# A change to a kernel

A Trainium2 kernel in raw Bass. Each change is traced through the code before it is run; then its result is given, and at the end why.

## The inputs

The reference program's inputs, by name, type and shape:

~~~text
L0_attn_x: float32 [8, 1024, 128]
L0_attn_cos: float32 [256, 128]
L0_attn_sin: float32 [256, 128]
L0_attn_Wq: float32 [128, 1024]
L0_attn_Wk: float32 [128, 3072]
L0_attn_Wv: float32 [128, 3072]
L0_attn_Wb: float32 [128, 24]
L0_attn_Wa: float32 [128, 8]
L0_attn_A_log: float32 [8]
L0_attn_dt_bias: float32 [8]
L0_attn_conv_q: float32 [1024, 4]
L0_attn_conv_k: float32 [3072, 4]
L0_attn_conv_v: float32 [3072, 4]
L0_attn_Wg: float32 [128, 1024]
L0_attn_rms_weight: float32 [128]
L0_attn_Wo: float32 [1024, 128]
L0_ffn_centroids: float32 [8, 128]
L0_ffn_Wp: float32 [128, 128]
L0_ffn_bp: float32 [128]
L0_ffn_W1: float32 [8, 128, 512]
L0_ffn_b1: float32 [8, 512]
L0_ffn_W2: float32 [8, 512, 128]
L0_ffn_b2: float32 [8, 128]
~~~

## The kernel

This version passes the check below. Parts that the changes do not touch are left out, as marked.

~~~python
from contextlib import ExitStack
import concourse.bass as bass
from concourse import mybir
ALU = mybir.AluOpType
ACT = mybir.ActivationFunctionType
AX = mybir.AxisListType
F32 = mybir.dt.float32
P = 128
NB, NT = 8, 1024
NHEAD = 8
NHH = 3
TAPS = 4
HALO = TAPS - 1
CT = 32
R = CT * NHH
NSC = NB * NT // P
CPS = P // CT
NCH = NSC * CPS
TILES = NHEAD * (1 + 2 * NHH)
BK = CT
NBK = R // BK
SLOTS = 14
assert SLOTS * CPS == TILES
LH = 4
STEPS = 8
# ... lines 26 to 31 stand in the diff
EPS_RMS = 1e-5
EPS_LN = 1e-5
NE, FF = 8, 512
FC = NE * FF // P
FT = 512
FQ = FT // P
MAX_NORM = 0.95
def need(eng, sem, value):
    if isinstance(value, int) and value <= 0:
        return
    eng.wait_ge(sem, value)
def known(value, low, high):
    return not isinstance(value, int) or low <= value < high
def over(ap, shape, axis):
    return ap.unsqueeze(axis).broadcast_to(shape)
def tile_of(m):
    nv = NHH * NHEAD
    if m < nv:
        return "v", m % NHH, m // NHH
# ... lines 51 to 54 left out
def attn_consts():
# ... lines 56 to 59 left out
    after = (k[:, None] > tok[None, :]).astype(np.float32)
    upto = (k[:, None] <= tok[None, :]).astype(np.float32)
    j, i = row[:R, None], row[None, :R]
    earlier = np.zeros((R, P), np.float32)
# ... lines 64 to 81 left out
C_ID, C_AFTER, C_UPTO, C_EARLY, C_FIRST = 0, P, 2 * P, 3 * P, 4 * P
# ... lines 83 to 87 left out
C_LOWER = C_KEEP + NSC
C_ALL = C_LOWER + NE * NE
def attention_part(nc, x, Wq, Wk, Wv, Wb, Wa, A_log, dt_bias, conv_q, conv_k, conv_v, Wg, rms_weight, Wo,
                   consts, x1):
    ctx = ExitStack()
    with ctx:
        def sb(name, shape):
            return ctx.enter_context(nc.sbuf_tensor(name, shape, F32))
        def pb(name, shape):
            return ctx.enter_context(nc.psum_tensor(name, shape, F32))
        def sem(name):
            return ctx.enter_context(nc.semaphore(name))
# ... lines 100 to 105 stand in the diff
        upto = C[R:P, C_UPTO:C_UPTO + P]
        earlier = C[0:R, C_EARLY:C_EARLY + P]
        first = C[0:R, C_FIRST:C_FIRST + BK]
        merge = [C[0:R, C_MERGE + BK * m:C_MERGE + BK * m + BK] for m in range(2)]
        unit = C[0:R, C_UNIT:C_UNIT + BK]
        perm = C[:, C_PERM:C_PERM + P]
        sign = C[:, C_SIGN:C_SIGN + 1]
        WQ = sb("WQ", [P, NHEAD, P])
        WK = sb("WK", [P, NHH * NHEAD, P])
        WV = sb("WV", [P, NHH * NHEAD, P])
# ... lines 116 to 118 left out
        CWK = sb("CWK", [P, NHH * NHEAD, TAPS])
        CWV = sb("CWV", [P, NHH * NHEAD, TAPS])
# ... lines 121 to 124 left out
        BETA = sb("BETA", [P, NCH, NHEAD])
        TAIL = sb("TAIL", [P, NCH, NHEAD])
        HEADD = sb("HEADD", [P, NCH, NHEAD])
        WHOLE = sb("WHOLE", [P, NCH, NHEAD])
        G = TAIL
        pctx = ExitStack()
        with pctx:
            def psb(name, shape):
                return pctx.enter_context(nc.sbuf_tensor(name, shape, F32))
            XL = psb("XL", [P, 2, 4, P])
            XLT = psb("XLT", [P, 2, 4 * P])
            RAW = psb("RAW", [P, 2, 16, CT])
            WALL = psb("WALL", [P, 4, CT])
            AEXP = psb("AEXP", [P, NHEAD])
            DTB = psb("DTB", [P, NHEAD])
            Y = psb("Y", [P, NCH, NHEAD])
# ... lines 141 to 151 stand in the diff
            NLOAD = NB * NT // 512
            flat = lambda t: t[:, :, :].rearrange("p a b -> p (a b)")
            NW = 19
            with nc.Block() as block:
                @block.sync
                def _(sp):
                    sp.dma_start(C[:, :], consts).then_inc(w_in, 16)
                    sp.wait_ge(wz, 1)
                    for g in range(4):
                        if g < NHH:
                            sp.dma_start(WALL[:, g, 0:NHEAD], Wb[:, g * NHEAD:(g + 1) * NHEAD]).then_inc(w_in, 16)
                        sp.dma_start(WALL[:, g, NHEAD:2 * NHEAD], Wa).then_inc(w_in, 16)
                    sp.dma_start(AEXP[:, :], A_log.partition_broadcast(P)).then_inc(w_in, 16)
                    sp.dma_start(DTB[:, :], dt_bias.partition_broadcast(P)).then_inc(w_in, 16)
                    for u in range(2):
                        sp.dma_start(XL[:, u], xf[512 * u:512 * (u + 1)].rearrange("(q p) d -> p q d", p=P)).then_inc(xl_in[u], 16)
                    sp.dma_start(WQ[:, :, :], Wq.rearrange("d (h c) -> d h c", c=P)).then_inc(w_in, 16)
                    sp.dma_start(WK[:, :, :], Wk.rearrange("d (h c) -> d h c", c=P)).then_inc(w_in, 16)
                    sp.dma_start(WV[:, :, :], Wv.rearrange("d (h c) -> d h c", c=P)).then_inc(w_in, 16)
                    sp.dma_start(WG[:, :], Wg).then_inc(w_in, 16)
                    sp.dma_start(WO[:, :, :], Wo.rearrange("(h e) d -> e h d", e=P)).then_inc(w_in, 16)
                    sp.dma_start(CWQ[:, :, :], conv_q.rearrange("(h c) t -> c h t", c=P)).then_inc(w_in, 16)
                    sp.dma_start(CWK[:, :, :], conv_k.rearrange("(h c) t -> c h t", c=P)).then_inc(w_in, 16)
                    sp.dma_start(CWV[:, :, :], conv_v.rearrange("(h c) t -> c h t", c=P)).then_inc(w_in, 16)
                    sp.dma_start(rms[:, :], rms_weight.unsqueeze(1)).then_inc(w_in, 16)
                    with sp.Fori(1, NLOAD // 2) as t:
# ... lines 178 to 189 stand in the diff
                    with pe.Fori(0, NLOAD // 2) as t:
                        for b in range(2):
                            n = 2 * t + b
                            pe.wait_ge(xl_in[b], 16 * (t + 1))
                            for q in range(4):
# ... lines 195 to 199 left out
                    pe.wait_ge(wz, 4)
                    pe.wait_ge(tv, 15)
                    for k in range(3 * NPC):
                        lhs = (upto, after, ones[R:P, :])[k % 3]
                        m = R if k % 3 == 1 else P
                        piece = flat(G)[R:P, PIECE * (k // 3):PIECE * (k // 3) + PIECE]
                        if k >= 2:
                            pe.wait_ge(tab_sb, k - 1)
                        pe.matmul(PTB[0:m, k % 2, 0:PIECE], lhs, piece, start=True, stop=True).then_inc(tab_ps, 1)
                    pe.wait_ge(prep, 5)
                    for k in range(3 * NPC, 4 * NPC):
# ... lines 211 to 216 stand in the diff
                    act.activation(AEXP[:, :], AEXP[:, :], ACT.Exp).then_inc(ta, 1)
                    with act.Fori(0, NLOAD // 2) as t:
                        for b in range(2):
                            n = 2 * t + b
                            act.wait_ge(xlt_ps, n + 1)
                            act.activation(XLT[:, b], PXT[:, b], ACT.Copy).then_inc(xlt_sb, 1)
                            act.wait_ge(raw_sb, n + 1)
                            act.activation(BETA[:, bass.ds(n * 16, 16), :], RAW[:, b, :, 0:NHEAD], ACT.Tanh, scale=0.5).then_inc(bt_sb, 1)
                    act.wait_ge(tv, 1)
                    act.activation(flat(U_), flat(U_), ACT.Exp, scale=-1.0).then_inc(ta, 1)
                    for k in range(3 * NPC):
                        to = (HEADD, TAIL, WHOLE)[k % 3]
                        m = R if k % 3 == 1 else P
                        act.wait_ge(tab_ps, k + 1)
                        act.activation(flat(to)[0:m, PIECE * (k // 3):PIECE * (k // 3) + PIECE], PTB[0:m, k % 2, 0:PIECE], ACT.Exp).then_inc(tab_sb, 1)
# ... lines 232 to 237 stand in the diff
                    with dve.Fori(0, NLOAD // 2) as t:
                        for b in range(2):
                            n = 2 * t + b
                            dve.wait_ge(raw_ps, n + 1)
                            dve.wait_ge(bt_sb, n)
                            dve.transpose(RAW[:, b].rearrange("p a b -> p (a b)"), PRW[:, b]).then_inc(raw_sb, 1)
                            dve.wait_ge(raw_sb, n + 1)
                            dve.tensor_tensor(Y[:, bass.ds(n * 16, 16), :], RAW[:, b, :, NHEAD:2 * NHEAD],
                                              over(DTB[:, :], [P, 16, NHEAD], 1), ALU.add).then_inc(aw_sb, 1)
                    y, u, z, z2, g = flat(Y), flat(U_), flat(Z), flat(Z2), flat(G)
# ... lines 248 to 269 left out
                    dve.tensor_tensor(G[:, :, :], G[:, :, :], over(AEXP[:, :], [P, NCH, NHEAD], 1), ALU.mult).then_inc(tv, 1)
# ... lines 271 to 274 left out
                    dve.tensor_scalar(flat(BETA), flat(BETA), 1.0, None, ALU.add).then_inc(prep, 1)
                    dve.tensor_scalar(WO[:, :, :], WO[:, :, :], rms[:, 0:1], None, ALU.mult)
                    dve.wait_ge(prep, 5)
                    dve.wait_ge(tab_sb, 4 * NPC)
                    dve.tensor_scalar(flat(HEADD), flat(HEADD), sign, None, ALU.mult)
                    dve.tensor_tensor(flat(TAIL)[0:R], flat(TAIL)[0:R], flat(BETA)[0:R], ALU.mult).then_inc(prep, 1)
# ... lines 281 to 283 left out
        XT = sb("XT", [P, 2, HALO + P])
        KQ = sb("KQ", [P, 2, NHEAD, CPS, P])
        VT = sb("VT", [P, 2, NHEAD, CPS, R])
        RING = 7
        CY = sb("CY", [P, RING, P])
        SSR = sb("SSR", [P, CPS, NHEAD])
        SSE = sb("SSE", [P, NHEAD])
        QSE = sb("QSE", [P, CPS, 2])
        RT = sb("RT", [P, NHEAD])
# ... lines 293 to 300 stand in the diff
        UQ = sb("UQ", [P, CPS, NHEAD, CT])
        KD = sb("KD", [R, CPS, NHEAD, P])
        VP = sb("VP", [P, 2, NHEAD, P])
        Y1 = sb("Y1", [R, NHEAD, BK])
        Y2 = sb("Y2", [R, NHEAD, BK])
# ... lines 306 to 314 left out
        S = sb("S", [P, NHEAD, P])
        GSIL = sb("GSIL", [P, CPS, 2, P])
        OSB = sb("OSB", [P, CPS, 2, P])
# ... lines 318 to 320 left out
        OG = sb("OG", [P, CPS, 2, P])
# ... lines 322 to 328 left out
        PP = pb("PP", [P, 3, 512])
        PI = pb("PI", [P, 512])
        PB = pb("PB", [P, 512])
        PA = pb("PA", [P, LH, P])
        PK = pb("PK", [P, NHEAD, P])
# ... lines 334 to 350 stand in the diff
                             "diag_sb", "join_ps", "join_sb"))
        ks_ps, b_sb, z_ps, z_sb, o_ps, o_sb, s_ps, s_sb = (sem(n) for n in (
            "ks_ps", "b_sb", "z_ps", "z_sb", "o_ps", "ao_sb", "s_ps", "s_sb"))
        gate_ps, gsil_sb, sso_sb, fa_sb, fb_sb, og_sb, ogt_ps, ogt_sb, wo_ps, y_sb, st_sb, mv_sb, rs_sb, x1_sb = (
            sem(n) for n in ("gate_ps", "gsil_sb", "sso_sb", "fa_sb", "fb_sb", "og_sb", "ogt_ps", "ogt_sb",
                             "wo_ps", "y_sb", "st_sb", "mv_sb", "rs_sb", "x1_sb"))
        READY = 9 + CPS * NHEAD
        def all_steps(eng, program):
            for i in range(2):
                for c in range(CPS):
                    program(i, i, c)
            with eng.Fori(1, NSC // 2) as t:
                for half in range(2):
                    for c in range(CPS):
                        program(2 * t + half, half, c)
            for i in range(NSC, NSC + 2):
                for c in range(CPS):
                    program(i, i % 2, c)
        def lagged(i, half, m):
            return (i - 1, 1 - half, m + TILES) if m < 0 else (i, half, m)
        def taps_of(m):
            kind, hh, h = tile_of(m)
            return {"q": CWQ[:, h], "k": CWK[:, hh * NHEAD + h], "v": CWV[:, hh * NHEAD + h]}[kind]
# ... lines 374 to 377 left out
        def when(i, c):
            n = 4 * i + c
            ahead, prep, invn, run = n, n - 4, n - 5, n - 6
            return ahead, prep, invn, run, *(known(w, 0, NCH) for w in (ahead, prep, invn, run))
        with nc.Block() as block:
            @block.sync
            def _(sp):
                def rows(i):
                    return xf[bass.ds(i * P, P)] if not isinstance(i, int) else xf[i * P:(i + 1) * P]
# ... lines 387 to 392 stand in the diff
                    if c == 1 and known(i - 2, 0, NSC):
                        need(sp, y_sb, i - 2)
                        sp.dma_start(XRES[:, half], rows(i - 2)).then_inc(xres_in[half], 16)
                    if c == 3 and known(i - 2, 0, NSC):
                        sp.wait_ge(x1_sb, i - 1)
                        sp.dma_start(out_rows(i - 2), X1[:, half]).then_inc(x1_out[half], 16)
                sp.dma_start(XR[:, 0], rows(0)).then_inc(xr_in[0], 16)
                all_steps(sp, program)
                for b in range(2):
                    sp.wait_ge(x1_out[b], 16 * (NSC // 2))
            @block.tensor
            def _(pe):
                def transpose_x(i, half):
                    pe.wait_ge(xr_in[half], 16 * ((i + 2 - half) // 2) if isinstance(i, int) else 8 * (i + 2 - half))
                    pe.transpose(PB[:, 0:P], XR[:, half], ident).then_inc(xt_ps, 1)
                def project(i, half, m):
                    kind, hh, h = tile_of(m)
# ... lines 410 to 420 stand in the diff
                    else:
                        pe.wait_ge(inv_sb, STEPS * w + k)
                    pe.sem_inc(begun, 1)
                    base, term, _ = stage_bufs(k)
# ... lines 425 to 432 left out
                def old_state(l, run, rs, rc):
                    need(pe, s_sb, 2 * run - 1 + l)
                    if l == 0:
                        if isinstance(run, int):
                            need(pe, o_sb, run)
                        need(pe, vp_sb, min(2 * run + 3, 2 * NCH) if isinstance(run, int) else 2 * run + 3)
                    else:
                        pe.wait_ge(b_sb, 2 * run + 1)
                    for h in heads[l]:
                        mm = pe.matmul(PA[:, h % LH], KQ[:, rs, h, rc], S[:, h], start=True, stop=True)
# ... lines 443 to 450 stand in the diff
                        need(pe, vp_sb, 2 * prep)
                    for h in heads[l]:
                        mm = pe.transpose(PK[:, h], KQ[:, sc, h, c], ident)
                    mm.then_inc(kr_ps, 1)
                def gram(l, c, sc, prep):
                    pe.wait_ge(kd_sb, 2 * prep + l + 1)
                    for h in heads[l]:
                        kq = KQ[:, sc, h, c]
                        mm = pe.matmul(PK[0:R, h], kq[:, 0:R], kq, start=True, stop=True)
                    mm.then_inc(kk_ps, 1)
                def solve(l, run, prep, do_prep):
                    pe.wait_ge(join_sb, 3 * run + 3)
                    pe.wait_ge(b_sb, 2 * run + 2)
                    if l == 1:
                        if do_prep:
                            pe.wait_ge(u_sb, 2 * prep + 1)
                        need(pe, s_sb, 2 * run - 1)
# ... lines 468 to 476 left out
                def new_state(l, run, rc, prep, do_prep):
                    if do_prep:
                        pe.wait_ge(u_sb, 2 * prep + l + 1)
# ... lines 480 to 483 left out
                def rows_v(l, c, sc, prep, run, do_run):
# ... lines 485 to 488 left out
                    else:
                        pe.wait_ge(u_sb, 2 * prep + 1)
                        if do_run:
                            pe.wait_ge(s_sb, 2 * run + 1)
# ... lines 493 to 495 left out
                def side_bank_free(i, c, run, do_run):
                    if c == 3 and known(i - 2, 0, NSC):
                        pe.wait_ge(y_sb, i - 1)
                    if c == 0 and known(i - 2, 0, NSC):
                        pe.wait_ge(gsil_sb, 2 * (i - 1))
                    if c == 0 and known(i, 1, NSC + 1):
                        pe.wait_ge(xt_sb, 2 * i + 2)
                    need(pe, join_sb, min(3 * run, 3 * NCH) if isinstance(run, int) else 3 * run)
                def program(i, half, c):
                    ahead, prep, invn, run, do_ahead, do_prep, do_inv, do_run = when(i, c)
                    sc = 1 - half
                    rc, rs = (c - 2) % 4, (half if c < 2 else 1 - half)
                    par = c % 2
                    out_now = c == 2 and known(i - 2, 0, NSC)
                    gate_now = c == 3 and known(i - 1, 0, NSC)
                    next_x = c == 3 and known(i + 1, 1, NSC)
# ... lines 512 to 535 stand in the diff
                                mm = pe.matmul(join[hi, h], U[:, par, h, hi], X3[:, h], start=True, stop=True)
                            mm.then_inc(join_ps, 1)
                        if k == 4 and do_run:
                            pe.wait_ge(join_sb, 3 * run + 1)
                            pe.sem_inc(begun, 1)
# ... lines 541 to 544 left out
                        if k == 6 and do_run:
# ... lines 546 to 550 left out
                        if k in (7, 9) and do_prep:
                            gram(k // 9, c, sc, prep)
                        if k in (8, 9) and do_run:
                            solve(k - 8, run, prep, do_prep)
                        if k == 11 and do_run:
                            read_out(run, rc)
                        if k in (11, 12) and do_run:
                            new_state(k - 11, run, rc, prep, do_prep)
                        if k in (12, 13) and do_prep:
                            rows_v(k - 12, c, sc, prep, run, do_run)
                        if k in (8, 10) and out_now:
                            l = (k - 8) // 2
                            if l == 0:
                                need(pe, join_sb, 3 * run + 3 if do_run else 0)
                                if not do_run:
                                    side_bank_free(i, c, run, do_run)
# ... lines 567 to 569 left out
                            for h in range(LH):
                                mm = pe.transpose(quad[:, h], OG[:, 2 * l + h // 2, h % 2], ident)
                            mm.then_inc(ogt_ps, 1)
                        if k in (8, 10) and gate_now:
                            l = (k - 8) // 2
# ... lines 575 to 582 stand in the diff
                                pe.wait_ge(gsil_sb, 2 * (i - 1) + 1)
                            wg = WG[:, :].rearrange("p (g j d) -> p g j d", g=2, j=LH)
                            for cc in range(2):
                                t0 = HALO + CT * (2 * l + cc)
                                for j in range(LH):
                                    mm = pe.matmul(quad[CT * j:CT * j + CT, 2 * cc:2 * cc + 2], XT[:, 1 - half, t0:t0 + CT], wg[:, :, j], start=True, stop=True)
                            mm.then_inc(gate_ps, 1)
                        if k == 12 and out_now:
                            pe.wait_ge(ogt_sb, 2 * (i - 1))
                            for h in range(NHEAD):
                                mm = pe.matmul(PB[:, 0:P], OGT[:, h], WO[:, h], start=(h == 0), stop=(h == NHEAD - 1))
                            mm.then_inc(wo_ps, 1)
                        if k == 12 and next_x:
# ... lines 596 to 603 stand in the diff
            @block.scalar
            def _(act):
                def program(i, half, c):
                    ahead, prep, invn, run, do_ahead, do_prep, do_inv, do_run = when(i, c)
                    rc, par = (c - 2) % 4, c % 2
# ... lines 609 to 621 stand in the diff
                            need(act, qse_sb, i - 1)
                            for h in heads[l]:
                                op = act.activation(EM[:, h], PK[:, h], ACT.Square, accum_out=SSR[:, c, h:h + 1])
                            op.then_inc(ssr_sb, 1)
                        if k in (0, 1) and out_now:
# ... lines 627 to 632 left out
                        if k == 2 and do_run:
                            act.wait_ge(join_ps, 3 * run + 1)
                            act.activation(GA[BK:2 * BK, :, 0:BK], join[BK:2 * BK, :, 0:BK], ACT.Copy, scale=-1.0)
                            act.activation(GA[2 * BK:R], join[2 * BK:R], ACT.Copy, scale=-1.0).then_inc(join_sb, 1)
                        if k == 4 and do_run:
                            act.wait_ge(join_ps, 3 * run + 2)
                            need(act, z_ps, 2 * run)
                            act.activation(YF[BK:2 * BK, :, 2 * BK:R], join[BK:2 * BK, :, 0:BK], ACT.Copy).then_inc(join_sb, 1)
                        if k in (5, 7) and do_prep:
                            l = k // 7
                            act.wait_ge(kds_sb, 2 * prep + l + 1)
# ... lines 644 to 646 left out
                            op.then_inc(kd_sb, 1)
                        if k == 6 and do_run:
                            act.wait_ge(join_ps, 3 * run + 3)
                            act.activation(YF[0:BK, :, BK:R], join[0:BK], ACT.Copy).then_inc(join_sb, 1)
                        if k in (8, 9) and do_run:
                            l = k - 8
                            act.wait_ge(z_ps, 2 * run + l + 1)
                            act.activation(BZ[0:R, lanes[l]], (PA[0:R, :], PK[0:R, 0:LH])[l], ACT.Copy).then_inc(z_sb, 1)
                        if k == 11 and do_run:
# ... lines 656 to 658 left out
                            act.activation(OSB[:, rc], PA[:, 0:2], ACT.Copy).then_inc(o_sb, 1)
                        if k in (8, 10) and out_now:
# ... lines 661 to 664 left out
                            act.activation(to, PB[:, :].rearrange("p (c h t) -> p c h t", c=2, h=NHEAD), ACT.Copy).then_inc(ogt_sb, 1)
                        if k in (8, 10) and gate_now:
# ... lines 667 to 669 left out
                            act.activation(GSIL[:, 2 * l:2 * l + 2], PB[:, :].rearrange("p (c g d) -> p c g d", c=2, g=2), ACT.Silu).then_inc(gsil_sb, 1)
                        if k in (12, 13) and do_prep:
                            l = k - 12
                            act.wait_ge(vr_ps, 2 * prep + l + 1)
                            act.wait_ge(rt_sb, prep + 1)
                            need(act, b_sb, 2 * (prep - 2) + l + 1)
                            for h in heads[l]:
                                op = act.activation(VP[0:R, par, h], row_bank(l, h), ACT.Copy, scale=RT[0:R, h:h + 1])
                            op.then_inc(vp_sb, 1)
                        j, jh, m = lagged(i, half, SLOTS * c + k - 3)
                        if known(j, 0, NSC):
                            T = TILES * j + m
                            kind, hh, h = tile_of(m)
                            act.wait_ge(taps_sb, 3 * (T + 1))
                            if kind != "v":
# ... lines 685 to 696 stand in the diff
            def _(dve):
                def tap(j, m, s):
                    T = TILES * j + m
                    dve.wait_ge(tap0_sb, T + 1)
                    need(dve, taps_sb, 3 * T + s - 1)
                    dve.scalar_tensor_tensor(CY[:, m % RING], ptile(m)[:, s:s + P], taps_of(m)[:, s:s + 1], CY[:, m % RING],
                                             ALU.mult, ALU.add).then_inc(taps_sb, 1)
                def inv_out(w, k):
                    dve.wait_ge(inv_ps, STEPS * w + k + 1)
                    base, _, to = stage_bufs(k)
                    if STAGES[k][0] == "W":
                        dve.tensor_tensor(WB[:, :, :], inv, over(merge[int(STAGES[k][1])], [R, NHEAD, BK], 1), ALU.mult).then_inc(inv_sb, 1)
                    else:
# ... lines 710 to 712 left out
                        dve.tensor_tensor(to[:, :, :], base[:, :, :], inv, ALU.subtract).then_inc(inv_sb, 1)
                def flip(to, of):
                    return dve.transpose(to[:, :, :].rearrange("p h c -> p (h c)"), of[:, :, :].rearrange("p h c -> p (h c)"))
                def add_state(l, run, part):
# ... lines 717 to 720 left out
                    if part == 1:
                        op.then_inc(s_sb, 1)
                def group(i, half, c, k, part):
                    ahead, prep, invn, run, do_ahead, do_prep, do_inv, do_run = when(i, c)
# ... lines 725 to 730 left out
                    if k in (3, 5) and do_prep and part == 0:
                        l = k // 5
                        dve.wait_ge(ssr_sb, 2 * prep + l + 1)
                        need(dve, rt_sb, prep)
                        dve.tensor_scalar(SSE[:, lanes[l]], SSR[:, c, lanes[l]], EPS_L2, None, ALU.add).then_inc(sse_sb, 1)
                        dve.wait_ge(sse_sb, 2 * prep + l + 1)
                        need(dve, kds_sb, 2 * prep - 1 + l)
                        dve.reciprocal(R2[0:R, lanes[l]], SSE[0:R, lanes[l]]).then_inc(r2_sb, 1)
                    if k == 10 and c == 3 and do_prep and part == 0:
                        dve.wait_ge(ssr_sb, 2 * prep + 2)
# ... lines 741 to 743 left out
                    if k in (2, 5) and do_run:
                        l = k // 5
                        if part == 0:
                            dve.wait_ge(ks_ps, 2 * run + l + 1)
                            dve.wait_ge(vp_sb, 2 * run + l + 1)
# ... lines 749 to 770 left out
                    if k in (7, 9) and do_prep:
                        l = k // 9
                        if part == 0:
                            dve.wait_ge(kk_ps, 2 * prep + l + 1)
                            dve.wait_ge(em_sb, 2 * prep + l + 1)
                            dve.tensor_tensor(U[:, par, lanes[l]], PK[0:R, lanes[l], 0:R], EM[0:R, lanes[l], 0:R], ALU.mult)
                        else:
                            dve.tensor_tensor(UQ[0:R, c, lanes[l]], PK[0:R, lanes[l], R:P], EM[0:R, lanes[l], R:P], ALU.mult).then_inc(u_sb, 1)
                    if k == 11 and do_run:
                        add_state(0, run, part)
                    if k == 12 and out_now and part == 0:
                        q = i - 2
                        dve.wait_ge(wo_ps, q + 1)
                        dve.wait_ge(xres_in[half], 8 * (q + 2 - half) if not isinstance(q, int) else 16 * ((q + 2) // 2))
                        dve.tensor_tensor(YL[:, :], PB[:, 0:P], XRES[:, half], ALU.add).then_inc(y_sb, 1)
# ... lines 786 to 791 left out
                        dve.tensor_scalar(MV[:, 1:2], MV[:, 1:2], EPS_LN, None, ALU.add).then_inc(mv_sb, 1)
                    if k == 1 and c == 3 and known(i - 2, 0, NSC) and part == 0:
                        q = i - 2
                        dve.wait_ge(rs_sb, q + 1)
                        need(dve, x1_out[half], 8 * (q - half) if not isinstance(q, int) else 16 * (q // 2))
# ... lines 797 to 803 stand in the diff
                    ahead, prep, invn, run, do_ahead, do_prep, do_inv, do_run = when(i, c)
                    rc, par = (c - 2) % 4, c % 2
                    out_now = c == 2 and known(i - 2, 0, NSC)
                    gate_now = c == 3 and known(i - 1, 0, NSC)
                    next_x = c == 3 and known(i + 1, 1, NSC)
                    for k in range(SLOTS):
                        if do_inv and k in INV_AT:
                            inv_out(invn, INV_AT[k])
                            if INV_AT[k] == 3:
                                dve.wait_ge(inv_sb, STEPS * invn + 4)
                                flip(XB, Y2).then_inc(x2t_sb, 1)
                            if INV_AT[k] == 7:
                                dve.wait_ge(inv_sb, STEPS * invn + 8)
# ... lines 817 to 831 left out
                def x_in(i, half):
                    dve.wait_ge(xt_ps, i + 1)
                    dve.tensor_copy(XT[:, half, HALO:], PB[:, 0:P]).then_inc(xt_sb, 1)
                    dve.tensor_scalar(XT[:, half, 0:HALO], XT[:, 1 - half, P:], C[:, bass.ds(C_KEEP + i % NSC, 1)],
# ... lines 836 to 845 left out
                for b in range(CPS):
                    for h in range(NHEAD):
                        dve.tensor_copy(UQ[R:P, b, h], ident[R:P, R:P]).then_inc(ready, 1)
                dve.wait_ge(ready, READY)
                x_in(0, 0)
# ... lines 851 to 861 stand in the diff
                    if do_run:
                        pool.wait_ge(inv_sb, STEPS * (run + 1))
                        need(pool, z_ps, 2 * run)
                        for b in range(NBK):
# ... lines 866 to 873 stand in the diff
                        pool.tensor_tensor(FB[:, :], FA[:, :], mhalf[:, :], ALU.pow).then_inc(fb_sb, 1)
                    if do_prep:
                        for l in range(2):
                            hs = lanes[l]
                            pool.wait_ge(r2_sb, 2 * prep + l + 1)
# ... lines 879 to 887 stand in the diff
                                               over(earlier[:, 0:R].rearrange("p (t s) -> p t s", s=NHH), [R, LH, CT, NHH], 1), ALU.mult)
                            pool.tensor_tensor(EM[0:R, hs, R:P], E2[:, hs], over(earlier[:, R:P], [R, LH, CT], 1), ALU.mult).then_inc(em_sb, 1)
                        need(pool, vp_sb, 2 * prep)
                        pool.wait_ge(sse_sb, 2 * prep + 2)
                        pool.tensor_tensor(RT[:, :], SSE[:, :], half4[:, :], ALU.pow).then_inc(rt_sb, 1)
                        pool.wait_ge(u_sb, 2 * prep + 2)
                        pool.wait_ge(rt_sb, prep + 1)
                        need(pool, inv_sb, STEPS * (prep - 1) + 4)
                        need(pool, x1t_sb, prep)
                        for b in range(NBK):
                            r = slice(BK * b, BK * b + BK)
                            pool.tensor_tensor(Y1[r, :, :], U[r, par, :, r], over(first[r, :], [BK, NHEAD, BK], 1), ALU.mult).then_inc(seed_sb, 1)
                            pool.wait_ge(seed_sb, NBK * prep + b + 1)
                        pool.tensor_tensor(Y1[:, :, :], Y1[:, :, :], over(unit, [R, NHEAD, BK], 1), ALU.add).then_inc(y1_sb, 1)
                    if c == 2 and known(i - 2, 0, NSC):
# ... lines 903 to 907 left out
def ffn_part(nc, x1, cent, Wp, bp, W1, b1, W2, b2, consts, out):
    ctx = ExitStack()
    with ctx:
        def sb(name, shape):
            return ctx.enter_context(nc.sbuf_tensor(name, shape, F32))
        def pb(name, shape):
            return ctx.enter_context(nc.psum_tensor(name, shape, F32))
        def sem(name):
            return ctx.enter_context(nc.semaphore(name))
        of = out.rearrange("b t d -> (b t) d")
        NI = NB * NT // FT
        C = sb("Cf", [P, C_ALL])
# ... lines 920 to 960 left out
        w_in, x_in, o_out = sem("w_inf"), [sem(f"xi_in{b}") for b in range(2)], [sem(f"o_out{b}") for b in range(2)]
        ms, cen, cen_ps = sem("ms"), sem("cen"), sem("cen_ps")
        (xt_ps, xt_sb, xh_ps, xh_sb, xh2_sb, dots_ps, dots_sb, pow_sb, rt, comb_sb, ct_ps, ct_sb, b2_ps, acc_sb,
         h_ps, h_sb, y_ps, ln, rs_sb, o_sb) = (sem(n) for n in (
# ... lines 965 to 970 left out
        with nc.Block() as block:
            @block.sync
            def _(sp):
                sp.dma_start(C[:, :], consts).then_inc(w_in, 16)
                sp.dma_start(CEN[:, :], cent).then_inc(w_in, 16)
                sp.dma_start(WP[:, :], Wp).then_inc(w_in, 16)
                sp.dma_start(BP[:, :], bp.unsqueeze(1)).then_inc(w_in, 16)
                sp.dma_start(W1S[:, :, :], W1.rearrange("e d f -> d e f")).then_inc(w_in, 16)
                sp.dma_start(B1S[:, :], b1.rearrange("e (c p) -> p (e c)", p=P), allow_slow_non_contiguous=True).then_inc(w_in, 16)
                sp.dma_start(W2S[:, :, :], W2.rearrange("e (c p) d -> p (e c) d", p=P)).then_inc(w_in, 16)
                sp.dma_start(B2S[:, :], b2).then_inc(w_in, 16)
                def load(u, b):
                    sp.dma_start(XI[:, b], x1[bass.ds(u * FT, FT)].rearrange("(q p) d -> p q d", p=P)).then_inc(x_in[b], 16)
                def step(t, b, more):
                    u = 2 * t + b
                    if more:
                        sp.wait_ge(xt_ps, u) if not isinstance(u, int) or u > 0 else None
                        sp.wait_ge(acc_sb, (NE + 1) * u - NE) if not isinstance(u, int) or u > 0 else None
                        load(u + 1, 1 - b)
                    sp.wait_ge(o_sb, u + 1)
                    sp.dma_start(of[bass.ds(u * FT, FT)].rearrange("(q p) d -> p q d", p=P), OUT[:, b]).then_inc(o_out[b], 16)
# ... lines 992 to 1002 left out
            def _(pe):
                pe.wait_ge(w_in, 16 * NWF)
# ... lines 1005 to 1078 left out
            def _(act):
                act.wait_ge(w_in, 16 * NWF)
# ... lines 1081 to 1106 left out
            def _(pool):
# ... lines 1108 to 1113 left out
                flat = lambda t: t[:, :, :].rearrange("p a b -> p (a b)")
                def roots(u):
# ... lines 1116 to 1118 left out
                    pool.tensor_tensor(flat(r8["sq"]), flat(r8["pr"]), hf[:, :], ALU.pow).then_inc(pow_sb, 1)
# ... lines 1120 to 1263 left out
def kernel(**inputs):
# ... lines 1265 to 1269 left out
    for name in _INS:
        a = np.ascontiguousarray(inputs[name])
        arrays[f"in_{name}"] = a
        args.append(nc.dram_tensor(f"in_{name}", a.shape, mybir.dt.from_np(a.dtype), kind="ExternalInput").ap())
# ... lines 1274 to 1282 left out
~~~

## The check

Each version is built for the chip and then run in the instruction-level simulator with its race detector on. The run must end, and the outputs must be finite and agree with the reference within bounds. A version can fail by a data race, a semaphore race, a deadlock, NaN or inf, wrong values, a read of memory that it has not written, or a refusal by the build. The simulator fills memory that was never written with NaN and refuses most reads of bytes that still belong to an earlier tile.

## Change 1, to the kernel above

~~~diff
--- before.py
+++ after.py
@@ -26,6 +26,10 @@
 INV_AT = {1: 0, 3: 1, 4: 2, 6: 3, 8: 4, 10: 5, 12: 6, 13: 7}
 PIECE = min(512, NCH * NHEAD)
 NPC = NCH * NHEAD // PIECE
+PBANK, CLOSE = [0, 1], (19, 53)
+for _m in range(2, TILES):
+    PBANK.append(PBANK[_m - 2] if _m in CLOSE else 3 - PBANK[_m - 1] - PBANK[_m - 2])
+assert len({PBANK[-2], PBANK[-1], PBANK[0]}) == 3 and PBANK[1] not in (PBANK[-1], PBANK[0])
 STAGES = ["W0", "H", "H1", "H2", "W1", "H", "H1", "H2"]
 assert len(STAGES) == STEPS
 EPS_L2 = 1e-6
@@ -100,6 +104,7 @@
         def sems(name, n=2):
             return [sem(f"{name}{k}") for k in range(n)]
         xf = x.rearrange("b t d -> (b t) d")
+        exd = nc.dram_tensor("exd", (NCH * NHEAD, CT * CT), F32, kind="Internal").ap()
         C = sb("C", [P, C_ALL])
         ident = C[:, C_ID:C_ID + P]
         after = C[R:P, C_AFTER:C_AFTER + R]
@@ -141,11 +146,16 @@
             U_ = psb("U_", [P, NCH, NHEAD])
             Z = psb("Z", [P, NCH, NHEAD])
             Z2 = psb("Z2", [P, NCH, NHEAD])
+            SPAN = psb("SPAN", [P, CT, CT])
+            EXS = psb("EXS", [P, 2, CT * CT])
+            NEX = NCH * NHEAD // P
             PXT = pctx.enter_context(nc.psum_tensor("PXT", [P, 2, 512], F32))
             PRW = pctx.enter_context(nc.psum_tensor("PRW", [P, 2, 512], F32))
             PTB = pctx.enter_context(nc.psum_tensor("PTB", [P, 2, 512], F32))
             w_in, wz, prep = sem("w_in"), sem("wz"), sem("prep")
             xl_in = sems("xl_in", 2)
+            ex_out = sems("ex_out", 2)
+            span_sb = sem("span_sb")
             xlt_ps, xlt_sb, raw_ps, raw_sb, aw_sb, bt_sb = (sem(n) for n in (
                 "xlt_ps", "xlt_sb", "raw_ps", "raw_sb", "aw_sb", "bt_sb"))
             tv, ta, tab_ps, tab_sb = sem("tv"), sem("ta"), sem("tab_ps"), sem("tab_sb")
@@ -178,12 +188,21 @@
                         for b in range(2):
                             sp.wait_ge(xlt_ps, 2 * t + b - 1)
                             sp.dma_start(XL[:, b], xf[bass.ds((2 * t + b) * 512, 512)].rearrange("(q p) d -> p q d", p=P)).then_inc(xl_in[b], 16)
+                    for w in range(NEX):
+                        sp.wait_ge(tab_sb, 4 * NPC + 2 * w + 2)
+                        sp.dma_start(exd[P * w:P * w + P], EXS[:, w % 2]).then_inc(ex_out[w % 2], 16)
+                    for b in range(2):
+                        sp.wait_ge(ex_out[b], 16 * ((NEX + 1 - b) // 2))
                 @block.gpsimd
                 def _(pool):
                     pool.memset(WALL[:, :, :], 0.0).then_inc(wz, 1)
                     pool.memset(ones[:, :], 1.0).then_inc(wz, 1)
                     pool.memset(half4[:, :], 0.5).then_inc(wz, 1)
                     pool.memset(mhalf[:, :], -0.5).then_inc(wz, 1)
+                    pool.wait_ge(w_in, 16 * NW)
+                    pool.wait_ge(wz, 4)
+                    pool.tensor_tensor(SPAN[R:P], over(C[R:P, C_AFTER + R:C_AFTER + P], [CT, CT, CT], 2),
+                                       over(upto[:, R:P], [CT, CT, CT], 1), ALU.mult).then_inc(span_sb, 1)
                 @block.tensor
                 def _(pe):
                     pe.wait_ge(w_in, 16 * NW)
@@ -211,6 +230,13 @@
                         pe.wait_ge(tab_sb, k - 1)
                         piece = flat(BETA)[:, PIECE * (k - 3 * NPC):PIECE * (k - 3 * NPC) + PIECE]
                         pe.matmul(PTB[:, k % 2, 0:PIECE], perm, piece, start=True, stop=True).then_inc(tab_ps, 1)
+                    pe.wait_ge(span_sb, 1)
+                    for w in range(NEX):
+                        for f in range(2):
+                            k = 4 * NPC + 2 * w + f
+                            pe.wait_ge(tab_sb, k - 1)
+                            pe.matmul(PTB[:, f], flat(G)[R:P, P * w:P * w + P],
+                                      SPAN[R:P, CT // 2 * f:CT // 2 * f + CT // 2].rearrange("p a b -> p (a b)"), start=True, stop=True).then_inc(tab_ps, 1)
                 @block.scalar
                 def _(act):
                     act.wait_ge(w_in, 16 * NW)
@@ -232,6 +258,11 @@
                     for k in range(3 * NPC, 4 * NPC):
                         act.wait_ge(tab_ps, k + 1)
                         act.activation(flat(BETA)[:, PIECE * (k - 3 * NPC):PIECE * (k - 3 * NPC) + PIECE], PTB[:, k % 2, 0:PIECE], ACT.Copy).then_inc(tab_sb, 1)
+                    for w in range(NEX):
+                        need(act, ex_out[w % 2], 16 * (w // 2))
+                        for f in range(2):
+                            act.wait_ge(tab_ps, 4 * NPC + 2 * w + f + 1)
+                            act.activation(EXS[:, w % 2, 512 * f:512 * f + 512], PTB[:, f], ACT.Exp).then_inc(tab_sb, 1)
                 @block.vector
                 def _(dve):
                     dve.wait_ge(w_in, 16 * NW)
@@ -293,8 +324,7 @@
         R2 = sb("R2", [P, NHEAD])
         S1 = sb("S1", [P, NHEAD])
         KDS = sb("KDS", [P, NHEAD])
-        GM = sb("GM", [P, CPS, NHEAD, CT])
-        EX = sb("EX", [R, CPS, NHEAD, CT])
+        EX = sb("EX", [R, 2, NHEAD, CT])
         E2 = sb("E2", [R, NHEAD, CT])
         EM = sb("EM", [P, NHEAD, P])
         U = sb("U", [R, 2, NHEAD, R])
@@ -334,17 +364,18 @@
         inv = PI[0:R, 0:NHEAD * BK].rearrange("p (h c) -> p h c", h=NHEAD)
         join = PB[0:R, :].rearrange("p (h c) -> p h c", h=NHEAD)
         quad = PB[:, :].rearrange("p (h c) -> p h c", h=4)
-        ptile = lambda m: PP[:, m % 3, 0:HALO + P]
+        ptile = lambda m: PP[:, PBANK[m], 0:HALO + P]
         row_bank = lambda l, h: (PA, PK)[l][0:R, h % LH]
         lanes = [slice(0, 4), slice(4, 8)]
         heads = [range(0, 4), range(4, 8)]
+        e_in = sems("e_in")
         ready, begun = sem("ready"), sem("begun")
         qse_sb = sem("qse_sb")
         xr_in, xres_in, x1_out = sems("xr_in"), sems("xres_in"), sems("x1_out")
         xt_ps, xt_sb, proj_ps, tap0_sb, taps_sb, kqv_sb = (sem(n) for n in (
             "xt_ps", "xt_sb", "proj_ps", "tap0_sb", "taps_sb", "kqv_sb"))
-        gm_sb, d_ps, e_sb, kr_ps, ssr_sb, sse_sb, r2_sb, rt_sb, s1_sb, kds_sb, e2_sb, em_sb, kd_sb, kk_ps, u_sb = (
-            sem(n) for n in ("gm_sb", "d_ps", "e_sb", "kr_ps", "ssr_sb", "sse_sb", "r2_sb", "rt_sb", "s1_sb", "kds_sb",
+        kr_ps, ssr_sb, sse_sb, r2_sb, rt_sb, s1_sb, kds_sb, e2_sb, em_sb, kd_sb, kk_ps, u_sb = (
+            sem(n) for n in ("kr_ps", "ssr_sb", "sse_sb", "r2_sb", "rt_sb", "s1_sb", "kds_sb",
                              "e2_sb", "em_sb", "kd_sb", "kk_ps", "u_sb"))
         vr_ps, vp_sb, seed_sb, y1_sb, x1t_sb, x2t_sb, x3t_sb, inv_ps, inv_sb, diag_sb, join_ps, join_sb = (
             sem(n) for n in ("vr_ps", "vp_sb", "seed_sb", "y1_sb", "x1t_sb", "x2t_sb", "x3t_sb", "inv_ps", "inv_sb",
@@ -387,6 +418,12 @@
                 def out_rows(i):
                     return x1[bass.ds(i * P, P)] if not isinstance(i, int) else x1[i * P:(i + 1) * P]
                 def program(i, half, c):
+                    w = 4 * i + c - 3
+                    if known(w, 0, NCH):
+                        need(sp, e2_sb, 2 * (w - 1))
+                        rows_of = exd[bass.ds(w * NHEAD, NHEAD)] if not isinstance(w, int) else exd[w * NHEAD:(w + 1) * NHEAD]
+                        for s in range(NHH):
+                            sp.dma_start(EX[s:R:NHH, (c + 1) % 2], rows_of.rearrange("h (j t) -> j h t", j=CT)).then_inc(e_in[(c + 1) % 2], 16)
                     if c == 0 and known(i + 1, 1, NSC):
                         need(sp, xt_ps, i)
                         sp.dma_start(XR[:, 1 - half], rows((i + 1) % NSC)).then_inc(xr_in[1 - half], 16)
@@ -410,11 +447,12 @@
                     T = TILES * i + m
                     if m == 0:
                         pe.wait_ge(xt_sb, 2 * i + 2)
-                    need(pe, taps_sb, 3 * (T - 1) if m < 2 else 3 * (T - 2))
+                    need(pe, taps_sb, 3 * (T - 1) if m in CLOSE else 3 * (T - 2))
                     w = {"q": WQ[:, h], "k": WK[:, hh * NHEAD + h], "v": WV[:, hh * NHEAD + h]}[kind]
                     pe.matmul(ptile(m), w, XT[:, half], start=True, stop=True).then_inc(proj_ps, 1)
                 def invert(w, par, k):
                     if k == 0:
+                        need(pe, inv_sb, STEPS * w)
                         pe.wait_ge(x1t_sb, w + 1)
                     elif k == 4:
                         pe.wait_ge(x2t_sb, w + 1)
@@ -443,8 +481,6 @@
                     mm.then_inc(ks_ps, 1)
                 def rows_k(l, i, c, sc, prep, run):
                     pe.wait_ge(kqv_sb, TILES * i - (LH if l == 0 and c == 0 else 0))
-                    if l == 0 and c == 0:
-                        pe.wait_ge(e_sb, 2 * i)
                     need(pe, u_sb, 2 * prep - 1 + l)
                     need(pe, s_sb, 2 * run - 1 + l)
                     if l == 0:
@@ -512,24 +548,15 @@
                     for k in range(SLOTS):
                         if do_inv and k in INV_AT:
                             invert(invn, 1 - par, INV_AT[k])
-                        if k == 0 and c == 0 and do_prep:
-                            side_bank_free(i, c, run, do_run)
-                            pe.wait_ge(gm_sb, prep + CPS)
-                            pe.matmul(PB[0:R, :], after, GM[R:P, 0:2], start=True, stop=True).then_inc(d_ps, 1)
-                            need(pe, s_sb, 2 * run - 1)
-                            need(pe, u_sb, 2 * prep - 1)
-                            need(pe, vp_sb, 2 * prep)
-                            pe.matmul(PK[0:R, 0:LH], after, GM[R:P, 2:4], start=True, stop=True).then_inc(d_ps, 1)
+                        if known(i, 0, NSC):
+                            project(i, half, SLOTS * c + k)
                         if k in (1, 4) and do_run:
                             old_state(k // 4, run, rs, rc)
                         if k in (1, 3) and do_prep:
                             rows_k(k // 2, i, c, sc, prep, run)
                         if k == 2 and do_run:
                             pe.wait_ge(x3t_sb, run + 1)
-                            if do_prep and c == 0:
-                                pe.wait_ge(e_sb, 2 * i)
-                            else:
-                                side_bank_free(i, c, run, do_run)
+                            side_bank_free(i, c, run, do_run)
                             mid, hi = slice(BK, 2 * BK), slice(2 * BK, R)
                             for h in range(NHEAD):
                                 pe.matmul(join[mid, h, 0:BK], U[:, par, h, mid], X3[:, h, 0:BK], start=True, stop=True)
@@ -575,8 +602,6 @@
                             if l == 0:
                                 if do_run:
                                     pe.wait_ge(join_sb, 3 * run + 3)
-                                else:
-                                    need(pe, e_sb, 2 * i)
                                 if known(i - 2, 0, NSC):
                                     pe.wait_ge(y_sb, i - 1)
                             else:
@@ -596,8 +621,6 @@
                             if gate_now:
                                 pe.wait_ge(gsil_sb, 2 * i)
                             transpose_x(i + 1, 1 - half)
-                        if known(i, 0, NSC):
-                            project(i, half, SLOTS * c + k)
                 pe.wait_ge(ready, READY)
                 transpose_x(0, 0)
                 all_steps(pe, program)
@@ -609,13 +632,12 @@
                     out_now = c == 2 and known(i - 2, 0, NSC)
                     gate_now = c == 3 and known(i - 1, 0, NSC)
                     for k in range(SLOTS):
-                        if k == 0 and c == 0 and do_prep:
-                            need(act, e2_sb, 2 * prep)
-                            flat = lambda t: t.rearrange("p c h t -> p (c h t)")
-                            act.wait_ge(d_ps, 2 * i - 1)
-                            act.activation(flat(EX[:, 0:2]), PB[0:R, :], ACT.Exp).then_inc(e_sb, 1)
-                            act.wait_ge(d_ps, 2 * i)
-                            act.activation(flat(EX[:, 2:4]), PK[0:R, 0:LH].rearrange("p h c -> p (h c)"), ACT.Exp).then_inc(e_sb, 1)
+                        if known(i, 0, NSC):
+                            m = SLOTS * c + k
+                            T = TILES * i + m
+                            act.wait_ge(proj_ps, T + 1)
+                            need(act, kqv_sb, T - RING + 1)
+                            act.activation(CY[:, m % RING], ptile(m)[:, 0:P], ACT.Copy, scale=taps_of(m)[:, 0:1]).then_inc(tap0_sb, 1)
                         if k in (1, 3) and do_prep:
                             l = k // 2
                             act.wait_ge(kr_ps, 2 * prep + l + 1)
@@ -685,12 +707,6 @@
                                 need(act, ks_ps, 2 * CPS * (j - 1))
                             to = {"v": VT[:, jh, h, :, hh:R:NHH], "k": KQ[:, jh, h, :, hh:R:NHH], "q": KQ[:, jh, h, :, R:P]}[kind]
                             act.activation(to, CY[:, m % RING].rearrange("p (c t) -> p c t", c=CPS), ACT.Silu).then_inc(kqv_sb, 1)
-                        if known(i, 0, NSC):
-                            m = SLOTS * c + k
-                            T = TILES * i + m
-                            act.wait_ge(proj_ps, T + 1)
-                            need(act, kqv_sb, T - RING + 1)
-                            act.activation(CY[:, m % RING], ptile(m)[:, 0:P], ACT.Copy, scale=taps_of(m)[:, 0:1]).then_inc(tap0_sb, 1)
                 act.wait_ge(ready, READY)
                 all_steps(act, program)
             @block.vector
@@ -797,7 +813,7 @@
                         dve.tensor_scalar(X1[:, half], YL[:, :], MV[:, 0:1], RS[:, 0:1], ALU.subtract, ALU.mult).then_inc(x1_sb, 1)
                     if k == 12 and next_x and part == 0:
                         x_in(i + 1, 1 - half)
-                    if k == 13 and do_prep and part == 1:
+                    if k == 12 and do_prep and part == 1:
                         dve.wait_ge(y1_sb, prep + 1)
                         flip(XB, Y1).then_inc(x1t_sb, 1)
                 def program(i, half, c):
@@ -851,11 +867,6 @@
                 all_steps(dve, program)
             @block.gpsimd
             def _(pool):
-                def decay(ahead, i, c):
-                    need(pool, d_ps, 2 * i)
-                    pool.tensor_tensor(GM[R:P, c], over(G[R:P, ahead, :], [CT, NHEAD, CT], 2),
-                                       over(upto[:, R:P], [CT, NHEAD, CT], 1), ALU.mult).then_inc(gm_sb, 1)
-                    pool.wait_ge(gm_sb, ahead + 1)
                 def program(i, half, c):
                     ahead, prep, invn, run, do_ahead, do_prep, do_inv, do_run = when(i, c)
                     par = c % 2
@@ -866,8 +877,6 @@
                             r = slice(BK * b, BK * b + BK)
                             pool.tensor_tensor(YF[r, :, r], Y3[r, :, :], over(ones[r, 0:BK], [BK, NHEAD, BK], 1), ALU.mult).then_inc(diag_sb, 1)
                             pool.wait_ge(diag_sb, NBK * run + b + 1)
-                    if do_ahead:
-                        decay(ahead, i, c)
                     if c == 2 and known(i - 2, 0, NSC):
                         pool.wait_ge(fa_sb, 2 * (i - 1))
                         need(pool, og_sb, 2 * (i - 2))
@@ -879,9 +888,9 @@
                             pool.tensor_tensor(S1[0:R, hs], R2[0:R, hs], BETA[0:R, prep, hs], ALU.mult).then_inc(s1_sb, 1)
                             need(pool, kd_sb, 2 * prep - 1 + l)
                             pool.tensor_tensor(KDS[0:R, hs], R2[0:R, hs], TAIL[0:R, prep, hs], ALU.mult).then_inc(kds_sb, 1)
-                            pool.wait_ge(e_sb, 2 * i)
+                            pool.wait_ge(e_in[c % 2], 48 * (2 * (i - 1) + c // 2 + 1))
                             pool.wait_ge(s1_sb, 2 * prep + l + 1)
-                            pool.tensor_tensor(E2[:, hs], EX[:, c, hs], over(S1[0:R, hs], [R, LH, CT], 2), ALU.mult).then_inc(e2_sb, 1)
+                            pool.tensor_tensor(E2[:, hs], EX[:, c % 2, hs], over(S1[0:R, hs], [R, LH, CT], 2), ALU.mult).then_inc(e2_sb, 1)
                             pool.wait_ge(e2_sb, 2 * prep + l + 1)
                             need(pool, u_sb, 2 * prep - 1 + l)
                             pool.tensor_tensor(EM[0:R, hs, 0:R].rearrange("p h (t s) -> p h t s", s=NHH), over(E2[:, hs], [R, LH, CT, NHH], 3),
~~~

### Trace

1. Hunks in order.
 - PBANK/CLOSE: tile-to-bank table for PP, with asserts.
 - `exd`: internal DRAM, (2048, 1024) F32.
 - Prologue: SPAN, EXS, `ex_out`, `span_sb`. SP stores EXS; Pool builds SPAN; PE adds 32 matmuls into PTB; ACT adds 32 Exp.
 - Main tensors: GM gone, EX now two slots.
 - `ptile` uses PBANK; `e_in` added; gm_sb, d_ps, e_sb gone.
 - SP main: three EX loads per chunk.
 - PE: CLOSE wait in `project`, new `inv_sb` wait in `invert`, e_sb waits removed, D matmuls removed, `project` moved to slot start.
 - ACT: Exp removed, tap0 moved to slot start.
 - DVE: `flip(XB, Y1)` moves from slot 13 to slot 12.
 - Pool: decay removed, `e_in` wait, EX index `c % 2`.

2. Bank table. m=0..18 cycles 0,1,2, with 17→2 and 18→0. m=19 copies 17→2, then 20→1, 21→0, 22→2. From 18 the cycle is 0,2,1, so 50→1, 51→0, 52→2. m=53 copies 51→0, then 54→1, 55→2. The asserts see {1,2,0}, and bank 1 not in (2,0), so both hold.

3. Does each `project` wait cover the previous user of its bank? `3 * (T - 2)` means tiles through T-3 are tapped; `3 * (T - 1)` means through T-2. Tile 19 reuses 17 and 53 reuses 51, both in CLOSE. Tile 20 reuses 16, 21 reuses 18, 22 reuses 19, 54 reuses 50, 55 reuses 52. At the wrap 0 reuses 53, 1 reuses 54, 2 reuses 55, each T-3. ACT's tap0 precedes the taps through `tap0_sb`, so both readers are done. No PP bank clash.

4. Prologue arithmetic. SPAN[k,j,t] = (k>j)·(k≤t), from after columns 96..127 and upto columns 96..127, both 32x32 broadcast to [32,32,32]. K is partitions 96..127, stationary `flat(G)[R:P, 128w:128w+128]`, output [128,512], one bank. G aliases TAIL, but ACT writes TAIL only at `[0:m]` with m=R, and DVE only at `[0:R]`, so rows 96..127 survive. The result per (chunk, head) row is the decay sum over j<k≤t, which the removed GM product gave. For t<j the sum is zero and its Exp is 1, later masked by `earlier`, as in the removed form.

5. Prologue counts: NPC=4, NEX=16. PE at k=16 waits `tab_sb` 15, so the bank 0 read of k=14 is done; k=17 waits 16; the last, k=47, waits 46. ACT waits tab_ps 17 first and 48 last. SP waits `tab_sb` 18 for w=0 and 48 for w=15. ACT before rewriting slot 0 at w=2 needs ex_out[0] 16; at w=15 it needs ex_out[1] 112, seven stores. SP's closing waits are 17//2=8 and 16//2=8 stores, 128 each, so DRAM data has landed before the main block. Pool waits for NW=19 loads; the printed DMAs count 1+7+2+5+3+1=19. SP needs only wz≥1 to issue them, and that memset comes first.

6. Space. The prologue grows by 4096+8192 bytes. Its printed tensors reach about 57 KiB, while KQ (32 KiB), VT (24 KiB) and KD (16 KiB) alone exceed that in the later phase, which itself shrinks by 6 KiB. No growth in the peak follows.

7. EX loads. At step n, w=n-3, while that step's prep is n-4, so w is used one step later. i=0,c=3 gives w=0 into slot 0, read at i=1,c=0 with `c % 2`=0. Rows s, s+3,... take token j, matching the interleave `hh:R:NHH`. Source [32,8,32] matches destination [32,8,32]; the partition step of 3 is in dim 0, and later dims remain within a partition. At i=64, c=0..2 gives 253..255 and c=3 is excluded: 256 loads in all.

8. Can `e_in` be met by wrong increments? Three loads give 48. For w=0 Pool waits 48·1; for i=2,c=1 (prep 5) it waits e_in[1] 48·3, that is w=1,3,5. The load of w+2 waits e2_sb 2(w+1), after both Pool reads of w, so no later increments are in flight at either wait. This keeps the Trainium skill's DMA-engine warning on sharing a semaphore satisfied: each wait is the full total of everything issued. The same e2_sb wait closes the overwrite of the slot.

9. SP order. At step n SP waits for e2 of chunk n-5, produced at step n-1. Its other waits (xt_ps i, y_sb i-2, x1_sb i-1 at c=3, from DVE slot 1 of that step) lie no later than step n. The load needed at n+1 is issued at the head of n. No cycle.

10. Removed waits. In `rows_k` the e_sb wait guarded the PK use by the D matmul, now absent; the u_sb, s_sb and vp_sb guards remain. At k=2,c=0 `side_bank_free` now applies directly, with gsil_sb 2(i-1), xt_sb 2i+2 and join_sb 3run. Is PB free at i=1, when c=0 has no run? The first PB write is at c=2, and `project` with m=0 already waited xt_sb 4, both increments of x_in(1). Gate with no run: c=3, i=1..64 gives run 1..253, always known, so the deleted else branch was never taken.

11. Flip in slot 12. Stage 7 still runs in slot 13. Two dangers arise: PI overwritten early, and XB rewritten while read. The first closes by `need(pe, inv_sb, STEPS * w)` at stage 0, which the old flip position supplied. For the second, XB-ready waits appear only at k=0 and k=4, the W stages; H stages use WB after its inv_sb increment by all signs, but the matmul operands are left out. DVE passed inv_ps of stages 4..6 before this flip, so a W-stage reader is finished. Y1 needs u_sb from DVE slot 9 and nothing later, so `y1_sb` arrives.

12. Moved project and tap0. ACT at slot m has already issued silu through T-4, and `T - RING + 1` needs only through T-7, so CY reuse holds. PE's `project` at slot start needs taps of m-3, or m-2 for 19 and 53. At 19 (c=1,k=5), DVE slot 5 waits on ks_ps from PE slot 4 and ssr_sb from ACT slot 3, both before. At 53 (c=3,k=11), DVE `add_state(0)` in slot 11 depends on PE's `new_state`, behind `project(53)`. If taps of 51 ran in slot 11 after that wait, a cycle would form; if they run by slot 10, none. The DVE tap calls are in lines left out, so this is not settled on the page. `x_in` at slot 12 reaches `project` m=0 only in the next step, with PE slot 13 free to go.

13. Weighing. Every printed count, slot and bank closes. The riskiest new access is the EX slot reload by DMA, closed by `need(sp, e2_sb, 2 * (w - 1))`. What remains is the unseen tap lag against the early `project(53)`, and the unseen operands of stage 7. No printed line yields a fault, so a pass is expected, with deadlock the leading alternative.

Verdict before the run: it passes the check (chance of passing: 76 in 100).

### Result

The version passed the check. It also gave the right result on a Trainium2 chip.

## Why change 1 passed

A near version failed with a data race:

~~~text
RaceCondition: Serialization hazard (Pool instruction with Q7 core 6 writing SBUF partitions 96-111 then Pool instruction with Q7 core 0 writing SBUF partitions 96-111): the earlier instruction is Pool instruction #8 and engine Pool is only synchronized with Pool instructions through #5 when the current instruction issues; two Q7 cores both reading, or both writing, the same 16 SBUF partitions at the same time can corrupt data and hang the Pool engine (seen on trn2 hardware). Make the Pool engine wait for the earlier instruction's completion before it issues the current one.
Earlier instruction:
[cut]
~~~

From that version to this one:

~~~diff
--- before.py
+++ after.py
@@ -201,4 +201,5 @@
                     pool.memset(mhalf[:, :], -0.5).then_inc(wz, 1)
                     pool.wait_ge(w_in, 16 * NW)
+                    pool.wait_ge(wz, 4)
                     pool.tensor_tensor(SPAN[R:P], over(C[R:P, C_AFTER + R:C_AFTER + P], [CT, CT, CT], 2),
                                        over(upto[:, R:P], [CT, CT, CT], 1), ALU.mult).then_inc(span_sb, 1)
~~~

The easiest place to break is the new prologue multiply on Pool. The earlier Pool work is four memsets; those of `ones`, `half4` and `mhalf` are not covered by the load wait. `SPAN[R:P]` starts at partition 96. Cores are counted from an operand's start (settled fact), so core 0 writes 96-111 there, while for a memset starting at 0 core 6 writes 96-111. The buffers differ, but the message's rule concerns two Q7 cores writing the same 16 partitions at once. The Trainium skill's GPSIMD page adds that consecutive Pool instructions are no barrier between cores.

`pool.wait_ge(wz, 4)` makes Pool wait for all four memset completions. The near version lacks only that line and fails with cores 6 and 0 on 96-111. `pool.wait_ge(w_in, 16 * NW)` does not replace it: SP issues most of those loads after `sp.wait_ge(wz, 1)`, which proves only the first memset. This fits "only synchronized with Pool instructions through #5": #5 is likely the `WALL` memset and #8 the `mhalf` one. The message does not name them.

Elsewhere the passing code holds by `need(sp, e2_sb, 2 * (w - 1))` for the EX slots and by the CLOSE waits for the PP banks. No run removed those lines.

The trace in hindsight. The forecast was right, but the trace missed the risk that the near version exposes. Step 5 checked Pool's load count and never tested the start-96 multiply against the memsets or cited Pool's `wz` wait, so step 13's "Every printed count, slot and bank closes" left that pair unexamined. Steps 2, 3 and 8 carry the rest of the pass; their banks and counts recount correctly.

Step 7 is false in "256 loads in all": 256 chunks with NHH = 3 give 768 `dma_start` calls, the three per chunk that step 8 uses.

Steps 11 and 12 rested on left-out stage operands and tap calls. The passing run settles the doubt about a deadlock at `project(53)` and the use of XB in stage 7 for this version.

To carry over. When a Pool instruction with a non-zero start partition is added, map its Q7 cores from that start and check that a wait or an explicit drain on Pool covers the completion of every earlier Pool instruction whose other cores read the same partitions that it reads, or write the same partitions that it writes, even in different buffers. A DMA wait covers only the Pool instructions whose completion a wait or an explicit drain had already shown to the issuing engine when it issued the DMA.
